# A change to a kernel

A Trainium2 kernel in raw Bass. Each change is traced through the code before it is run; then its result is given, and at the end why.

## The inputs

The reference program's inputs, by name, type and shape:

~~~text
L0_attn_x: float32 [4, 512, 512]
L0_attn_Wq: float32 [512, 2048]
L0_attn_Wk: float32 [512, 2048]
L0_attn_Wv: float32 [512, 2048]
L0_attn_Wproj: float32 [2048, 512]
L0_attn_q_rms_w: float32 [128]
L0_attn_k_rms_w: float32 [128]
L0_attn_subln_w: float32 [128]
L0_ffn_w_router: float32 [512, 8]
L0_ffn_w_fc: float32 [8, 512, 512]
L0_ffn_w_proj: float32 [8, 512, 512]
~~~

## The kernel

This version passes the check below. Parts that the changes do not touch are left out, as marked.

~~~python
from contextlib import ExitStack
import numpy as np
import concourse.bass as bass
from concourse import mybir
dt = mybir.dt
F32, F32R = dt.float32, dt.float32r
ALU = mybir.AluOpType
ACT = mybir.ActivationFunctionType
AX = mybir.AxisListType
P = 128
QB = 4
QP = P // QB
B, T, C = 4, 512, 512
H, D = 16, 128
EPS = 1e-5
NT = B * T // P
TB = T // P
CT = C // P
HG = 4
NHG = H // HG
GW = HG * D
MASKED = 1e30
GROUP_SLOPE = 2.0 ** (-HG / 2)
E = 8
F = 512
FT = F // P
SLOT_TILES = 2 * NT + E - 1
REGION_TILES = NT + 1
SPARE_TILE = E * REGION_TILES
X_CLEARED = 2
# ... lines 31 to 36 left out
WB = 24
RAW = 8
# ... lines 39 to 44 left out
def piece(n):
    return (n + NT - 1) % NT * (QB * (NHG + 1)) + (n + NT - 1) // NT
def block_columns(ap):
# ... lines 48 to 58 stand in the diff
def rows_of(ap):
    return ap.rearrange("o p c -> (o p) c")
# ... lines 61 to 67 stand in the diff
    with ctx:
        def sb(name, shape, dtype=F32):
            return ctx.enter_context(nc.sbuf_tensor(name, shape, dtype))
        slopes = sb("slopes", [P, HG])
        qkw = sb("qkw", [P, 2])
        q_scale = sb("q_scale", [P, 1])
        half = sb("half", [P, HG])
# ... lines 75 to 77 left out
        kt_lo = sb("kt_lo", [P, 2, HG, T], F32R)
        vs = sb("vs", [P, 2, TB, GW])
# ... lines 80 to 87 stand in the diff
        prob_t = sb("prob_t", [P, T])
        dist = prob_t
        small = sb("small", [P, 64])
        k_ms, q_ms, y_ms = small[:, 0:4], small[:, 4:8], small[:, 8:12]
        k_r, q_r, y_r = small[:, 24:28], small[:, 28:32], small[:, 32:36]
        least = small[:, 36:40]
        row_sum = small[:, 40:48]
        def ps(name):
            return ctx.enter_context(nc.psum_tensor(name, [P, GW], F32))
        k_ps, q_ps, v_ps = ps("k_ps"), ps("q_ps"), ps("v_ps")
        kt_ps, qt_ps = ps("kt_ps"), out_first
        score_ps, prob_ps, y_ps = ps("score_ps"), ps("prob_ps"), ps("y_ps")
# ... lines 100 to 103 left out
        w_rounded, w_ready = sem("w_rounded"), sem("w_ready")
        x_rounded, x_ready = sem("x_rounded"), sem("x_ready")
        k_projected, q_projected, v_projected = sem("k_projected"), sem("q_projected"), sem("v_projected")
        k_squared, q_squared, y_squared = sem("k_squared"), sem("q_squared"), sem("y_squared")
        k_summed, q_summed, y_summed = sem("k_summed"), sem("q_summed"), sem("y_summed")
        k_rstd, q_rstd, y_rstd = sem("k_rstd"), sem("q_rstd"), sem("y_rstd")
        k_normed, q_normed, y_normed = sem("k_normed"), sem("q_normed"), sem("y_normed")
        k_turned, q_turned = sem("k_turned"), sem("q_turned")
        k_rounded, q_rounded = sem("k_rounded"), sem("q_rounded")
        k_ready, q_ready, v_ready = sem("k_ready"), sem("q_ready"), sem("v_ready")
        scored, logits_ready, probs_ready = sem("scored"), sem("logits_ready"), sem("probs_ready")
        probs_turned, prob_t_ready = sem("probs_turned"), sem("prob_t_ready")
# ... lines 116 to 121 stand in the diff
        y_slots = slots_y.rearrange("(k p) c -> k p c", p=P)
        block = ctx.enter_context(nc.Block())
        its = NHG * B
        def w_block(group_parity, m, c):
            return group_parity * 3 * CT + m * CT + c
        def raw_block(it, m):
            return ((it + 1) % 2) * CT + m
        FIRST = ((1, 0), (0, CT), (2, 0))
        last_it = its - 1
# ... lines 131 to 137 stand in the diff
                sp.nop(nofuse=True).then_inc(y_stored[b], 16)
            first = w_all[0:CT, :, :].rearrange("c p (m j) -> m p c j", m=3)
            sp.dma_start(x_raw[:, 0, :], x_t[0]).then_inc(x_loaded[0], 16)
            for m, at in FIRST[0:2]:
                if m == 1:
                    for c in range(CT):
                        sp.dma_start(w_raw[:, at + c, :], first[m][:, c, :]).then_inc(k_first[c], 16)
                else:
                    sp.dma_start(w_raw[:, at:at + CT, :], first[m]).then_inc(w_first[m], 16)
# ... lines 147 to 149 left out
            sp.wait_ge(w_ready, CT)
            sp.dma_start(w_raw[:, 0:CT, :], first[2]).then_inc(w_first[2], 16)
            sp.dma_start(x_raw[:, 1, :], x_t[1]).then_inc(x_loaded[1], 16)
            sp.dma_start(dist[:, :], dist_d).then_inc(dist_loaded, 16)
            sp.dma_start(subln[:, :], subln_d).then_inc(early_loaded, 16)
# ... lines 155 to 160 stand in the diff
            def body(it, last):
                sp.wait_ge(w_ready, it * 3 + 3 * (CT - 1) + 1)
# ... lines 163 to 179 stand in the diff
                            .then_inc(x_loaded[i % 2], 16)
# ... lines 181 to 183 left out
                    tiles = slice(n * X_CLEARED, (n + 1) * X_CLEARED) if last else bass.ds(n * X_CLEARED, X_CLEARED)
                    sp.dma_start(x_slots[:, tiles, :], zeros_d.unsqueeze(1).to_broadcast([P, X_CLEARED, C]))\
# ... lines 186 to 191 stand in the diff
            sp.dma_start(x_slots[:, its * TB * X_CLEARED:, :], zeros_d.unsqueeze(1).to_broadcast([P, left, C]))\
                .then_inc(x_cleared, 16)
            body(last_it, True)
            sp.wait_ge(y_stored[0], 16 * (((NHG - 1) * NT + 2) // 2 + 2))
            sp.wait_ge(y_turned, NHG)
            load_blocks(sp, w_raw[:, CT:2 * CT, :], y_scratch, 1, y_loaded[1])
            sp.wait_ge(y_normed, its * TB + 1)
# ... lines 199 to 225 stand in the diff
                nc.scalar.activation(one(vs[:, bass.ds(parity, 1), i, :]), v_ps[:, :], ACT.Copy)\
                    .then_inc(v_ready, 1)
            def round_first(m, at, first=0, last=CT):
                for c in range(first, last):
# ... lines 230 to 233 left out
                    nc.scalar.activation(w_hi[:, w_block(0, m, c), :], w_raw[:, at + c, :], ACT.Copy)\
                        .then_inc(w_rounded, 1)
            def round_y(g):
                act.wait_ge(y_turned, g + 1)
                nc.scalar.activation(yt_hi[:, g, :], turned[g % 2], ACT.Copy, scale=subln[:, 0:1])\
                    .then_inc(yt_rounded, 1)
            def round_last(h):
# ... lines 241 to 270 stand in the diff
                                             bias=least[:, h:h + 1],
                                             accum_out=row_sum[:, (i % 2) * HG + h:(i % 2) * HG + h + 1])\
                            .then_inc(probs_ready, 1)
                    def keep_prob_t(h):
                        act.wait_ge(probs_turned, n * HG + h + 1)
# ... lines 276 to 305 stand in the diff
                    keep_prob_t(2)
# ... lines 307 to 327 stand in the diff
        @block.gpsimd
        def _(pool):
            def rstd(ms, r, summed, ready, count):
                pool.wait_ge(summed, count)
                nc.gpsimd.tensor_tensor(r, ms, half[:, :], ALU.pow).then_inc(ready, 1)
            def rstd_y(count):
                rstd(y_ms, y_r, y_summed, y_rstd, count)
            def rstd_kq(count):
                rstd(k_ms, k_r, k_summed, k_rstd, count)
                rstd(q_ms, q_r, q_summed, q_rstd, count)
# ... lines 338 to 348 stand in the diff
            rstd_y(its * TB + 1)
        @block.vector
# ... lines 351 to 363 stand in the diff
                                        y_r.unsqueeze(1).unsqueeze(3).to_broadcast([P, QB, HG, QP]), ALU.mult)\
                    .then_inc(y_normed, 1)
            def split_x(parity, count):
# ... lines 367 to 388 stand in the diff
            nc.vector.memset(row_sum, 1.0).then_inc(set_up, 1)
            def split_first(s, m, at, first=0, last=CT):
                for c in range(first, last):
                    dve.wait_ge(w_rounded, s * CT + c + 1)
                    blk = w_block(0, m, c)
                    nc.vector.tensor_tensor(w_lo[:, blk, :], w_raw[:, at + c, :], w_hi[:, blk, :],
# ... lines 395 to 419 stand in the diff
                    nc.vector.tensor_scalar(bias[:, h, :], dist[:, :], slopes[:, h:h + 1], None, ALU.mult)\
                        .then_inc(biases_set, 1)
                dve.wait_ge(biases_set, HG)
                dve.nop(nofuse=True)
            def next_biases(hg):
                dve.wait_ge(logits_ready, (hg + 1) * B * TB * HG)
# ... lines 426 to 428 left out
                dve.wait_ge(biases_set, hg * HG + 2 * HG)
                dve.nop(nofuse=True)
            def turn_y(g, tile=0):
                if tile * NHG + g >= 2:
                    dve.wait_ge(yt_ready, tile * NHG + g - 1)
                nc.vector.transpose(turned_columns(turned[g % 2]), w_raw[:, CT + g, :]).then_inc(y_turned, 1)
            def split_y(g):
                dve.wait_ge(yt_rounded, g + 1)
                nc.vector.scalar_tensor_tensor(yt_lo[:, g, :], turned[g % 2], subln[:, 0:1],
                                               yt_hi[:, g, :], ALU.mult, ALU.subtract).then_inc(yt_ready, 1)
            def split_last(h):
                dve.wait_ge(wp_rounded, h + 1)
                blk = proj_block((NHG - 1) * HG + h)
                nc.vector.tensor_tensor(w_lo[:, blk, :], w_raw[:, last_block[h], :], w_hi[:, blk, :],
                                        ALU.subtract).then_inc(wp_ready, 1)
            def body(hg, b, last):
                it = hg * B + b
                for i in range(TB):
                    n = it * TB + i
# ... lines 448 to 453 stand in the diff
                        nc.vector.tensor_tensor_reduce(
                            out=logit[:, 0:width], in0=score_ps[:, 0:width],
# ... lines 456 to 491 stand in the diff
                        dve.wait_ge(y_loaded[1], 16 * QB)
                        turn_y(0, 1)
# ... lines 494 to 507 stand in the diff
                with dve.Fori(0, B) as b:
                    body(hg, b, False)
                next_biases(hg)
# ... lines 511 to 517 stand in the diff
        def _(pe):
            def project(out, m, x_buf, parity, first=0, last=3 * CT):
                for s in range(first, last):
                    c, part = divmod(s, 3)
                    xs = (x_hi, x_hi, x_lo)[part][:, x_buf, c * P:(c + 1) * P]
                    ws = one((w_hi, w_lo, w_hi)[part][:, bass.ds(w_block(parity, m, c), 1), :])
                    mm = nc.tensor.matmul(out[:, :], xs, ws, start=(s == 0), stop=(s == 3 * CT - 1))
                return mm
            def turn(out, src, done):
                for h in range(HG):
                    mm = nc.tensor.transpose(out[:, h * P:(h + 1) * P], src[:, h * D:(h + 1) * D], ident[:, :])
                mm.then_inc(done, 1)
# ... lines 530 to 539 left out
            pe.wait_ge(set_up, 5)
            pe.wait_ge(x_ready, 1)
            project_first(0, k_ps, 0, 1)
            keep_busy(5)
            project_first(0, k_ps, 1, 4).then_inc(k_projected, 1)
            keep_busy(6)
            project_first(1, q_ps).then_inc(q_projected, 1)
            pe.wait_ge(const_loaded, 48)
            pe.wait_ge(k_normed, 1)
# ... lines 549 to 556 stand in the diff
                    pe.wait_ge(wp_ready, HG)
                for h in range(HG):
                    for part in range(3):
                        ys = (yt_hi, yt_hi, yt_lo)[part][:, g, h * P:(h + 1) * P]
                        ws = (w_hi, w_lo, w_hi)[part][:, proj_block(g * HG + h), :]
                        mm = nc.tensor.matmul(out_first[:, :], ys, ws, start=(g == h == part == 0),
                                              stop=(g == NHG - 1 and h == HG - 1 and part == 2))
                return mm
            def body(it, last):
# ... lines 566 to 575 stand in the diff
                                             start=True, stop=True).then_inc(scored, 1)
                            return
                        for part in range(3):
                            qs = (qt_hi, qt_hi, qt_lo)[part][:, h, :]
                            keys = one((kt_hi, kt_lo, kt_hi)[part][:, bass.ds(now, 1), h, 0:width])
# ... lines 581 to 597 left out
                    if i == 0:
                        pe.wait_ge(k_first_kept, it + 1)
                    else:
# ... lines 601 to 642 stand in the diff
                        project_y(3).then_inc(projected, 1)
            with pe.Fori(0, last_it) as it:
                body(it, False)
            body(last_it, True)
    def wait_for_y(engine):
        engine.wait_ge(y_stored[0], 16 * (its * TB // 2 + 2))
        engine.wait_ge(y_stored[1], 16 * (its * TB // 2 + 1))
# ... lines 650 to 660 left out
def mixture_phase(nc, sem, y_scratch, subln, out_first, seam, wait_for_y, x_d, w_experts,
                   x1_now, slot_now, x_cleared, zeros, slots_x, slots_g, slots_y, y_cleared, out_d, tables, shared,
                  x_nat, turned, route_tables, const_loaded, x_loaded):
    ident, w_raw, w_hi, w_lo, x1, slot, we_split, raw_loaded, dispatched, gates_sent = shared
    end_i, n_tiles, bases, owner, from_tile, tables_known = tables
    y_turned, yt_rounded, yt_ready, projected, wp_loaded, wp_rounded, wp_ready, y_loaded = seam
    ctx = ExitStack()
    with ctx:
        def sb(name, shape, dtype=F32):
            return ctx.enter_context(nc.sbuf_tensor(name, shape, dtype))
        w_r, before, experts, run, floors, tiles, past = route_tables
# ... lines 672 to 679 left out
        half = sb("half2", [P, 1])
# ... lines 681 to 689 left out
        logits = sb("logits", [P, E])
# ... lines 691 to 726 left out
        set_up = sem("p_set_up")
        summed, stats_done = sem("res_summed"), sem("stats_done")
# ... lines 729 to 766 left out
            def round_y(g, count, s):
                act.wait_ge(y_turned, count)
                if s is not None and g == NHG - 1:
                    act.wait_ge(projected, s + 1)
                elif s is not None:
                    act.wait_ge(group_projected, (s - 1) * (NHG - 1) + g + 1)
                nc.scalar.activation(yt_hi[:, g, :], turned[g % 2], ACT.Copy, scale=subln[:, 0:1])\
                    .then_inc(yt_rounded, 1)
# ... lines 775 to 851 left out
            def turn_y(src, g, split):
                dve.wait_ge(yt_ready, split)
                nc.vector.transpose(turned_columns(turned[g % 2]), src[:, g, :]).then_inc(y_turned, 1)
            def split_y(g, count):
                dve.wait_ge(yt_rounded, count)
                nc.vector.scalar_tensor_tensor(yt_lo[:, g, :], turned[g % 2], subln[:, 0:1],
                                               yt_hi[:, g, :], ALU.mult, ALU.subtract).then_inc(yt_ready, 1)
# ... lines 859 to 1039 left out
            def project(b, g):
                for h in range(HG):
                    for part in range(3):
                        ys = (yt_hi, yt_hi, yt_lo)[part][:, g, h * P:(h + 1) * P]
                        ws = (w_hi, w_lo, w_hi)[part][:, proj_block(g * HG + h), :]
                        mm = nc.tensor.matmul(out_ps[b][:, :], ys, ws, start=(g == h == part == 0),
                                              stop=(g == NHG - 1 and h == HG - 1 and part == 2))
                return mm
# ... lines 1048 to 1083 left out
        WT = CT + FT
# ... lines 1085 to 1089 left out
        ahead = sb("ahead", [P, E])
# ... lines 1091 to 1128 left out
        def slot_steps(engine, slot_step, first=0):
# ... lines 1130 to 1259 left out
            def round_x(b, count):
                act.wait_ge(xs_turned, count)
                nc.scalar.activation(xt_hi[:, b, :], xt_ps[b][:, :], ACT.Copy).then_inc(xt_rounded, 1)
# ... lines 1263 to 1310 left out
            def split_x(b, count):
                dve.wait_ge(xt_rounded, count)
                nc.vector.tensor_tensor(xt_lo[:, b, :], xt_ps[b][:, :], xt_hi[:, b, :], ALU.subtract)\
                    .then_inc(xt_ready, 1)
            def square(b, count):
                dve.wait_ge(relu_done, count)
                nc.vector.tensor_tensor(hid[:, b, :], relu[:, :], relu[:, :], ALU.mult).then_inc(hid_ready, 1)
# ... lines 1318 to 1502 left out
        def _(pe):
# ... lines 1504 to 1509 stand in the diff
    ctx = ExitStack()
    with ctx:
        def sem(name):
            return ctx.enter_context(nc.semaphore(name))
        def sb(name, shape, dtype=F32):
            return ctx.enter_context(nc.sbuf_tensor(name, shape, dtype))
        w_raw = sb("w_raw", [P, RAW, GW])
        w_hi = sb("w_hi", [P, WB, GW], F32R)
        w_lo = sb("w_lo", [P, WB, GW], F32R)
        ident = sb("ident", [P, P])
# ... lines 1520 to 1536 stand in the diff
            for t in range(2):
                sp.dma_start(x_nat[t], a["x"].rearrange("(t p) c -> t p c", p=P)[t]).then_inc(x_loaded[t], 16)
        def load_route_consts(sp):
            sp.dma_start(w_r, a["w_router"].rearrange("(c p) e -> p c e", p=P)).then_inc(const_loaded, 16)
            for dst, name in zip((before, experts, run, floors, tiles), ("before", "experts", "bases", "floors", "tiles")):
                sp.dma_start(dst, a[name]).then_inc(const_loaded, 16)
        early_loaded = sem("early_loaded")
        x_cleared, y_cleared = sem("x_cleared"), sem("y_cleared")
        out_first = ctx.enter_context(nc.psum_tensor("out_first", [P, GW], F32))
        seam = (sem("y_turned"), sem("yt_rounded"), sem("yt_ready"), sem("projected"), sem("wp_loaded"),
                sem("wp_rounded"), sem("wp_ready"), [sem("y_loaded0"), sem("y_loaded1")])
# ... lines 1548 to 1554 stand in the diff
                  sb("n_tiles", [P, E]),
                  sb("bases", [P, E]),
                  sb("owner", [P, SLOT_TILES], dt.int32),
                  sb("from_tile", [P, SLOT_TILES], dt.int32),
# ... lines 1559 to 1568 left out
def layout(inputs):
# ... lines 1570 to 1574 left out
    def rows(v):
# ... lines 1576 to 1580 left out
    experts = np.concatenate([np.asarray(inputs["L0_ffn_w_fc"]).reshape(E, CT, P, F),
                              np.asarray(inputs["L0_ffn_w_proj"]).reshape(E, FT, P, C)], axis=1)
    bases = np.arange(E) * REGION_TILES * P
    floors = bases[:, None] + np.concatenate([[-1], P * np.arange(1, NT)])[None, :]
# ... lines 1585 to 1596 left out
        "tiles": rows(np.repeat(np.arange(SLOT_TILES), E)),
# ... lines 1598 to 1609 left out
~~~

## The check

Each version is built for the chip and then run in the instruction-level simulator with its race detector on. The run must end, and the outputs must be finite and agree with the reference within bounds. A version can fail by a data race, a semaphore race, a deadlock, NaN or inf, wrong values, a read of memory that it has not written, or a refusal by the build. The simulator fills memory that was never written with NaN and refuses most reads of bytes that still belong to an earlier tile.

## Change 1, to the kernel above

~~~diff
--- before.py
+++ after.py
@@ -48,11 +48,12 @@
     return ap.rearrange("p (b h i) -> p b h i", b=QB, h=HG)
 def turned_columns(ap):
     return ap.rearrange("p (h a j) -> p a h j", h=HG, a=QB)
-def load_blocks(sp, dst, y_scratch, tile, done):
+def load_blocks(sp, dst, y_scratch, tile, done, first=0, last=NHG):
     for b in range(QB):
-        at = tile * (QB * (NHG + 1)) + b * (NHG + 1) + 1
-        rows = y_scratch[at:at + NHG, :, :] if isinstance(tile, int) else y_scratch[bass.ds(at, NHG), :, :]
-        sp.dma_start(dst[b * QP:(b + 1) * QP, :, :].rearrange("p g (a c) -> p (g a) c", a=QB),
+        at = tile * (QB * (NHG + 1)) + b * (NHG + 1) + 1 + first
+        n = last - first
+        rows = y_scratch[at:at + n, :, :] if isinstance(tile, int) else y_scratch[bass.ds(at, n), :, :]
+        sp.dma_start(dst[b * QP:(b + 1) * QP, first:last, :].rearrange("p g (a c) -> p (g a) c", a=QB),
                      rows.rearrange("g (a j) c -> j (g a) c", a=QB)).then_inc(done, 16)
 def one(ap):
     return ap.rearrange("p o c -> p (o c)")
@@ -61,7 +62,7 @@
 def attention_phase(nc, sem, x_t, w_all, qk_w, consts, y_scratch, ident, w_raw, w_hi, w_lo, early_loaded, subln_d, subln, yn,
                     w_last, out_first, seam, zeros_d, slots_x, slots_y, x_cleared, y_cleared, kept, early):
     ident_d, dist_d, slopes_d = consts
-    x_raw, kn, q_store, ksq, qsq = kept
+    x_raw, kq, kq_in, kq_scratch = kept
     load_first_x, load_route_consts = early
     y_turned, yt_rounded, yt_ready, projected, wp_loaded, wp_rounded, wp_ready, y_loaded = seam
     ctx = ExitStack()
@@ -80,8 +81,8 @@
         qt_hi = sb("qt_hi", [P, HG, P], F32R)
         qt_lo = sb("qt_lo", [P, HG, P], F32R)
         kt_first = sb("kt_first", [P, HG, P])
-        ysq = sb("ysq", [P, HG, D + 1])
-        qn, qt_first = q_store[:, 0:GW], q_store[:, P:P + GW].rearrange("p (h t) -> p h t", h=HG)
+        sq = sb("sq", [P, HG, D + 2])
+        kq_sq, y_sq, squares = sq[:, :, 0:D + 1], sq[:, :, 1:D + 2], sq[:, :, 1:D + 1]
         bias = sb("bias", [P, HG, T])
         logit = sb("logit", [P, T])
         prob = sb("prob", [P, T])
@@ -116,6 +117,7 @@
         y_done = sem("y_done")
         k_first_kept = sem("k_first_kept")
         y_stored = [sem("y_stored0"), sem("y_stored1")]
+        kq_stored, kq_loaded = sem("kq_stored"), sem("kq_loaded")
         set_up, scale_set, biases_set = sem("set_up"), sem("scale_set"), sem("biases_set")
         fill_set, dist_loaded = sem("fill_set"), sem("dist_loaded")
         x_slots = slots_x.rearrange("(k p) c -> p k c", p=P)
@@ -131,7 +133,12 @@
         LAST_STEP = its * TB - 1
         turned = (x_raw[:, 0, :], x_raw[:, 1, :])
         yt_hi, yt_lo = kt_hi[:, 0, :, :], kt_lo[:, 0, :, :]
-        last_block = (CT - 1, 0, 1, 2)
+        last_block = (0, 1, 2, CT - 1)
+        kn, qn = kq_in[:, 0:GW], kq_in[:, GW:2 * GW]
+        kt, qt = w_raw[:, CT - 1, :], w_raw[:, 2 * CT - 1, :]
+        qt_first = qt.rearrange("p (h t) -> p h t", h=HG)
+        kq_parts = kq[:, :].rearrange("p (b m h i) -> p m h b i", b=QB, m=2, h=HG)
+        in_parts = kq_in[:, :].rearrange("p (a m h i) -> p m a h i", a=QB, m=2, h=HG)
         @block.sync
         def _(sp):
             for b in range(2):
@@ -155,6 +162,22 @@
             for n in (2, 3):
                 sp.wait_ge(x_ready, n - 1)
                 sp.dma_start(x_raw[:, n % 2, :], x_t[n]).then_inc(x_loaded[n % 2], 16)
+            def store_kq(t):
+                sp.wait_ge(k_normed, t + 1)
+                sp.wait_ge(q_normed, t + 1)
+                sp.nop(nofuse=True)
+                sp.wait_ge(kq_loaded, (t - 1) * (16 * QB))
+                sp.dma_start(kq_scratch, kq[:, :]).then_inc(kq_stored, 16)
+            def load_kq(t):
+                sp.wait_ge(kq_stored, t * 16)
+                sp.nop(nofuse=True)
+                sp.wait_ge(k_turned, t)
+                sp.wait_ge(q_turned, t)
+                rows = kq_scratch.rearrange("(a j) (b c) -> b j a c", a=QB, b=QB)
+                for b in range(QB):
+                    sp.dma_start(kq_in[b * QP:(b + 1) * QP, :].rearrange("p (a c) -> p a c", a=QB), rows[b])\
+                        .then_inc(kq_loaded, 16)
+            store_kq(1)
             def store_y(n, b):
                 sp.dma_start(y_scratch[bass.ds(piece(n), QB, NHG + 1), :, :].rearrange("b t c -> t b c"),
                              yn[:, b, :].rearrange("p (b c) -> p b c", b=QB)).then_inc(y_stored[b], 16)
@@ -163,17 +186,23 @@
                 sp.dma_start(w_raw[:, bass.ds(raw_block(it, 0), 3), :].rearrange("p m j -> p (m j)"),
                              rows_of(w_all[bass.ds(it + CT, 1), :, :])).then_inc(w_loaded, 16)
                 for i in range(TB):
-                    if last:
+                    if last and i == TB - 1:
+                        sp.wait_ge(k_ready, its * TB)
+                        sp.wait_ge(q_ready, its * TB)
+                        load_blocks(sp, w_raw[:, CT:2 * CT, :], y_scratch, 0, early_loaded, NHG - 1, NHG)
+                        sp.dma_start(w_raw[:, last_block[i], :], w_last[:, i, :]).then_inc(wp_loaded, 16)
+                    else:
+                        load_kq(it * TB + i + 1)
+                    if last and i >= 1:
                         sp.wait_ge(w_ready, last_it * 3 + 3 * CT + i)
-                        sp.dma_start(w_raw[:, last_block[i], :], w_last[:, i, :]).then_inc(wp_loaded, 16)
+                        sp.dma_start(w_raw[:, last_block[i - 1], :], w_last[:, i - 1, :]).then_inc(wp_loaded, 16)
                     if last and i == TB - 1:
-                        sp.wait_ge(q_summed, its * TB)
-                        sp.wait_ge(q_turned, its * TB)
                         load_first_x(sp)
                         load_route_consts(sp)
-                    if last and i == 1:
+                    if last and i == 0:
                         sp.wait_ge(y_stored[1], 16 * (((NHG - 1) * NT + 1) // 2 + 2))
-                        load_blocks(sp, w_raw[:, CT:2 * CT, :], y_scratch, 0, early_loaded)
+                        sp.wait_ge(w_ready, last_it * 3 + 3 * CT)
+                        load_blocks(sp, w_raw[:, CT:2 * CT, :], y_scratch, 0, early_loaded, 0, NHG - 1)
                     if not last:
                         sp.wait_ge(x_ready, it * TB + i + 3)
                         sp.dma_start(x_raw[:, i % 2, :], rows_of(x_t[bass.ds((it * TB + i + 4) % NT, 1), :, :]))\
@@ -186,6 +215,8 @@
                         .then_inc(x_cleared, 16)
                     sp.dma_start(y_slots[n] if last else rows_of(y_slots[bass.ds(n, 1), :, :]), zeros_d)\
                         .then_inc(y_cleared, 16)
+                    if not (last and i >= TB - 2):
+                        store_kq(it * TB + i + 2)
             with sp.Fori(0, last_it) as it:
                 body(it, False)
             left = SPARE_TILE + 1 - its * TB * X_CLEARED
@@ -199,27 +230,30 @@
             store_y(its * TB, 0)
         @block.scalar
         def _(act):
-            def square(out, src, projected, count, done):
+            def square(src, projected, count, done, summed, last_sum):
                 act.wait_ge(projected, count)
-                nc.scalar.activation(out[:, :, 0:D], src[:, :].rearrange("p (h d) -> p h d", h=HG), ACT.Square,
+                if last_sum is not None:
+                    act.wait_ge(summed, last_sum)
+                nc.scalar.activation(squares, src[:, :].rearrange("p (h d) -> p h d", h=HG), ACT.Square,
                                      scale=float(D) ** -0.5).then_inc(done, 1)
-            def square_y(count):
+            def square_y(count, summed, last_sum):
                 if count is not None:
                     act.wait_ge(y_done, count)
-                nc.scalar.activation(ysq[:, :, 0:D].rearrange("p h (b i) -> p b h i", b=QB), block_columns(y_ps[:, :]),
+                act.wait_ge(summed, last_sum)
+                nc.scalar.activation(squares.rearrange("p h (b i) -> p b h i", b=QB), block_columns(y_ps[:, :]),
                                      ACT.Square, scale=float(D) ** -0.5).then_inc(y_squared, 1)
             def round_x(parity, loaded):
                 act.wait_ge(x_loaded[parity], loaded)
                 nc.scalar.activation(x_hi[:, parity, :], x_raw[:, parity, :], ACT.Copy).then_inc(x_rounded, 1)
-            def round_k(parity, i, count):
+            def round_k(parity, i, count, src):
                 act.wait_ge(k_turned, count)
                 nc.scalar.activation(
                     kt_hi[:, bass.ds(parity, 1), :, i * P:(i + 1) * P].rearrange("p a h t -> p (a h) t"),
-                    kt_ps[:, :].rearrange("p (h t) -> p h t", h=HG), ACT.Copy).then_inc(k_rounded, 1)
-            def round_q(i, count):
+                    src.rearrange("p (h t) -> p h t", h=HG), ACT.Copy).then_inc(k_rounded, 1)
+            def round_q(i, count, src):
                 act.wait_ge(q_turned, count)
                 out = qt_first if i == 0 else qt_hi[:, :, :]
-                nc.scalar.activation(out, qt_ps[:, :].rearrange("p (h t) -> p h t", h=HG),
+                nc.scalar.activation(out, src.rearrange("p (h t) -> p h t", h=HG),
                                      ACT.Copy, scale=q_scale[:, 0:1]).then_inc(q_rounded, 1)
             def keep_v(parity, i, count):
                 act.wait_ge(v_projected, count)
@@ -241,30 +275,35 @@
                 nc.scalar.activation(w_hi[:, proj_block((NHG - 1) * HG + h), :], w_raw[:, last_block[h], :], ACT.Copy)\
                     .then_inc(wp_rounded, 1)
             act.wait_ge(set_up, 1)
-            for sq in (ksq, qsq):
-                nc.scalar.activation(sq[:, :, D], half[:, :], ACT.Copy, scale=-2 * EPS).then_inc(set_up, 1)
+            nc.scalar.activation(sq[:, :, 0], half[:, :], ACT.Copy, scale=-2 * EPS).then_inc(set_up, 2)
             round_x(0, 16)
             round_first(*FIRST[0])
-            square(ksq, k_ps, k_projected, 1, k_squared)
+            square(k_ps, k_projected, 1, k_squared, None, None)
             round_first(*FIRST[1])
             round_first(*FIRST[2], 0, 1)
-            square(qsq, q_ps, q_projected, 1, q_squared)
+            square(q_ps, q_projected, 1, q_squared, k_summed, 1)
             round_first(*FIRST[2], 1, 3)
-            round_k(0, 0, 1)
+            round_k(0, 0, 1, kt_ps[:, :])
             round_first(*FIRST[2], 3, 4)
             round_x(1, 16)
             act.wait_ge(scale_set, 2)
-            round_q(0, 1)
+            round_q(0, 1, qt_ps[:, :])
+            square(k_ps, k_projected, 2, k_squared, q_summed, 1)
             keep_v(0, 0, 1)
+            round_x(0, 32)
+            square(q_ps, q_projected, 2, q_squared, k_summed, 2)
+            keep_v(0, 1, 2)
             act.wait_ge(set_up, 5)
-            nc.scalar.activation(ysq[:, :, D], row_sum[:, 4:8], ACT.Square, scale=EPS ** 0.5)
-            square_y(None)
+            nc.scalar.activation(sq[:, :, D + 1], row_sum[:, 4:8], ACT.Square, scale=EPS ** 0.5)
+            square_y(None, q_summed, 2)
             def body(it, last):
                 for i in range(TB):
                     n = it * TB + i
                     width = P * (i + 1)
                     nxt, nxt_i = (it % 2, i + 1) if i < TB - 1 else ((it + 1) % 2, 0)
+                    far, far_i = (it % 2, i + 2) if i < TB - 2 else ((it + 1) % 2, i + 2 - TB)
                     ahead = not (last and i == TB - 1)
+                    projects = not (last and i >= TB - 2)
                     def softmax(h):
                         act.wait_ge(logits_ready, n * HG + h + 1)
                         nc.scalar.activation(prob[:, 0:width], logit[:, 0:width], ACT.Exp, scale=-1.0,
@@ -276,30 +315,29 @@
                         nc.scalar.activation(prob_t[:, 0:width], prob_ps[:, 0:width], ACT.Copy)\
                             .then_inc(prob_t_ready, 1)
                     softmax(0)
-                    if ahead:
-                        square(ksq, k_ps, k_projected, n + 2, k_squared)
+                    if projects:
+                        square(k_ps, k_projected, n + 3, k_squared, y_summed, n + 1)
                     keep_prob_t(0)
-                    if not (last and i >= 2):
-                        round_x(i % 2, it * 32 + 16 * (i // 2 + 2))
+                    if not (last and i >= 1):
+                        round_x((i + 1) % 2, it * 32 + 16 * ((i + 3) // 2 + 1))
                     softmax(1)
-                    if ahead:
-                        square(qsq, q_ps, q_projected, n + 2, q_squared)
-                    else:
-                        act.wait_ge(early_loaded, 16 + 16 * QB)
-                        round_y(2)
+                    if projects:
+                        square(q_ps, q_projected, n + 3, q_squared, k_summed, n + 3)
                     keep_prob_t(1)
                     if not ahead:
                         round_y(3)
-                    if i < 3:
+                    for m in ((0, 1), (2,), (), ())[i]:
                         act.wait_ge(w_loaded, it * 16 + 16)
                         nc.scalar.activation(
-                            one(w_hi[:, bass.ds(w_block((it // CT + 1) % 2, i, it % CT), 1), :]),
-                            one(w_raw[:, bass.ds(raw_block(it, i), 1), :]), ACT.Copy).then_inc(w_rounded, 1)
+                            one(w_hi[:, bass.ds(w_block((it // CT + 1) % 2, m, it % CT), 1), :]),
+                            one(w_raw[:, bass.ds(raw_block(it, m), 1), :]), ACT.Copy).then_inc(w_rounded, 1)
                     softmax(2)
+                    if last and i == TB - 3:
+                        round_y(0)
                     if last and i == TB - 2:
-                        round_y(0)
+                        round_y(2)
                     if ahead:
-                        round_k(nxt, nxt_i, n + 2)
+                        round_k(nxt, nxt_i, n + 2, kt)
                     else:
                         act.wait_ge(wp_loaded, 16 * HG)
                         round_last(0)
@@ -307,21 +345,23 @@
                     if not ahead:
                         round_last(1)
                     softmax(3)
-                    if last and i == TB - 2:
+                    if last and i == TB - 3:
                         round_y(1)
-                    if ahead:
-                        round_q(nxt_i, n + 2)
-                    else:
+                    if i > 0 and ahead:
+                        round_q(nxt_i, n + 2, qt)
+                    elif not ahead:
                         round_last(2)
                     keep_prob_t(3)
-                    if ahead:
-                        keep_v(nxt, nxt_i, n + 2)
-                    else:
+                    if i == 0:
+                        round_q(nxt_i, n + 2, qt)
+                    if projects:
+                        keep_v(far, far_i, n + 3)
+                    if not ahead:
                         round_last(3)
                     now_half = slice((i % 2) * HG, (i % 2 + 1) * HG)
                     act.wait_ge(probs_ready, n * HG + HG)
-                    nc.scalar.activation(ysq[:, :, D], row_sum[:, now_half], ACT.Square, scale=EPS ** 0.5)
-                    square_y(n + 1)
+                    nc.scalar.activation(sq[:, :, D + 1], row_sum[:, now_half], ACT.Square, scale=EPS ** 0.5)
+                    square_y(n + 1, q_summed if projects else y_summed, n + 3 if projects else n + 1)
             with act.Fori(0, last_it) as it:
                 body(it, False)
             body(last_it, True)
@@ -338,11 +378,12 @@
             def body(it, last):
                 for i in range(TB):
                     rstd_y(it * TB + i + 1)
-                    if not (last and i == TB - 1):
-                        rstd_kq(it * TB + i + 2)
+                    if not (last and i >= TB - 2):
+                        rstd_kq(it * TB + i + 3)
             nc.gpsimd.memset(logit[:, 0:P], 0.0).then_inc(fill_set, 1)
             pool.wait_ge(set_up, 5)
             rstd_kq(1)
+            rstd_kq(2)
             with pool.Fori(0, last_it) as it:
                 body(it, False)
             body(last_it, True)
@@ -351,13 +392,23 @@
         def _(dve):
             def heads(ap):
                 return ap.rearrange("p (h d) -> p h d", h=HG)
-            def row_means(sq, ms, squared, count, done):
+            def row_means(terms, ms, squared, count, done):
                 dve.wait_ge(squared, count)
-                nc.vector.tensor_reduce(ms, sq[:, :, :], AX.X, ALU.add).then_inc(done, 1)
+                nc.vector.tensor_reduce(ms, terms, AX.X, ALU.add).then_inc(done, 1)
             def normalise(out, src, r, ready, count, done):
                 dve.wait_ge(ready, count)
                 nc.vector.tensor_tensor(heads(out), heads(src[:, :]),
                                         r.unsqueeze(2).to_broadcast([P, HG, D]), ALU.mult).then_inc(done, 1)
+            def normalise_part(m, src, r, ready, count, done):
+                dve.wait_ge(ready, count)
+                dve.wait_ge(kq_stored, (count - 2) * 16)
+                nc.vector.tensor_tensor(kq_parts[:, m], src[:, :].rearrange("p (h b i) -> p h b i", h=HG, b=QB),
+                                        r.unsqueeze(2).unsqueeze(3).to_broadcast([P, HG, QB, QP]), ALU.mult)\
+                    .then_inc(done, 1)
+            def turn_part(m, out, t, ready, done):
+                dve.wait_ge(kq_loaded, t * (16 * QB))
+                dve.wait_ge(ready, t)
+                nc.vector.transpose(turned_columns(out), in_parts[:, m]).then_inc(done, 1)
             def normalise_y(out, count):
                 dve.wait_ge(y_rstd, count)
                 nc.vector.tensor_tensor(block_columns(out), block_columns(y_ps[:, :]),
@@ -367,22 +418,22 @@
                 dve.wait_ge(x_rounded, count)
                 nc.vector.tensor_tensor(x_lo[:, parity, :], x_raw[:, parity, :], x_hi[:, parity, :],
                                         ALU.subtract).then_inc(x_ready, 1)
-            def split_q(i, count):
+            def split_q(i, count, src):
                 dve.wait_ge(q_rounded, count)
                 if i == 0:
                     dve.nop(nofuse=True).then_inc(q_ready, 1)
                     return
-                nc.vector.scalar_tensor_tensor(qt_lo[:, :, :].rearrange("p h t -> p (h t)"), qt_ps[:, :], q_scale[:, 0:1],
+                nc.vector.scalar_tensor_tensor(qt_lo[:, :, :].rearrange("p h t -> p (h t)"), src, q_scale[:, 0:1],
                                                qt_hi[:, :, :].rearrange("p h t -> p (h t)"), ALU.mult, ALU.subtract)\
                     .then_inc(q_ready, 1)
-            def keep_first_k(count):
+            def keep_first_k(count, src):
                 dve.wait_ge(k_rounded, count)
-                nc.vector.tensor_copy(kt_first[:, :, :].rearrange("p h t -> p (h t)"), kt_ps[:, :]).then_inc(k_first_kept, 1)
-            def split_k(parity, i, count):
+                nc.vector.tensor_copy(kt_first[:, :, :].rearrange("p h t -> p (h t)"), src).then_inc(k_first_kept, 1)
+            def split_k(parity, i, count, src):
                 dve.wait_ge(k_rounded, count)
                 hi, lo = (t[:, bass.ds(parity, 1), :, i * P:(i + 1) * P].rearrange("p a h t -> p (a h) t")
                           for t in (kt_hi, kt_lo))
-                nc.vector.tensor_tensor(lo, kt_ps[:, :].rearrange("p (h t) -> p h t", h=HG), hi, ALU.subtract)\
+                nc.vector.tensor_tensor(lo, src.rearrange("p (h t) -> p h t", h=HG), hi, ALU.subtract)\
                     .then_inc(k_ready, 1)
             nc.vector.memset(half[:, :], -0.5).then_inc(set_up, 1)
             nc.vector.memset(y_ps[:, :], 0.0).then_inc(set_up, 1)
@@ -395,25 +446,31 @@
                                             ALU.subtract).then_inc(w_ready, 1)
             split_x(0, 1)
             split_first(0, *FIRST[0])
-            row_means(ksq, k_ms, k_squared, 1, k_summed)
+            row_means(kq_sq, k_ms, k_squared, 1, k_summed)
             split_first(1, *FIRST[1])
-            normalise(kn[:, :], k_ps, k_r, k_rstd, 1, k_normed)
+            normalise(kn, k_ps, k_r, k_rstd, 1, k_normed)
             split_first(2, *FIRST[2], 0, 1)
-            row_means(qsq, q_ms, q_squared, 1, q_summed)
+            row_means(kq_sq, q_ms, q_squared, 1, q_summed)
             dve.wait_ge(const_loaded, 48)
             nc.vector.tensor_tensor(q_scale[:, :], qkw[:, 0:1], qkw[:, 1:2], ALU.mult).then_inc(scale_set, 1)
             dve.wait_ge(scale_set, 1)
             nc.vector.tensor_scalar(q_scale[:, :], q_scale[:, :], -float(D) ** -0.5, None, ALU.mult)\
                 .then_inc(scale_set, 1)
             split_first(2, *FIRST[2], 1, 2)
-            normalise(qn[:, :], q_ps, q_r, q_rstd, 1, q_normed)
+            normalise(qn, q_ps, q_r, q_rstd, 1, q_normed)
             split_first(2, *FIRST[2], 2, 3)
-            keep_first_k(1)
+            keep_first_k(1, kt_ps[:, :])
             split_first(2, *FIRST[2], 3, 4)
             split_x(1, 2)
-            split_k(0, 0, 1)
+            split_k(0, 0, 1, kt_ps[:, :])
             dve.wait_ge(scale_set, 2)
-            split_q(0, 1)
+            split_q(0, 1, qt_ps[:, :])
+            row_means(kq_sq, k_ms, k_squared, 2, k_summed)
+            split_x(0, 3)
+            normalise_part(1, k_ps, k_r, k_rstd, 2, k_normed)
+            row_means(kq_sq, q_ms, q_squared, 2, q_summed)
+            normalise_part(0, q_ps, q_r, q_rstd, 2, q_normed)
+            dve.wait_ge(w_ready, 3 * CT)
             dve.wait_ge(dist_loaded, 16)
             def set_biases():
                 for h in range(HG):
@@ -448,6 +505,7 @@
                     width = P * (i + 1)
                     nxt, nxt_i = (it % 2, i + 1) if i < TB - 1 else ((it + 1) % 2, 0)
                     ahead = not (last and i == TB - 1)
+                    projects = not (last and i >= TB - 2)
                     def logits(h):
                         dve.wait_ge(scored, n * HG + h + 1)
                         dve.nop(nofuse=True)
@@ -456,36 +514,45 @@
                             in1=bias[:, h, T - width:T], scale=1.0, scalar=3e38,
                             op0=ALU.add, op1=ALU.min, accum_out=least[:, h:h + 1]).then_inc(logits_ready, 1)
                     logits(0)
-                    row_means(ysq, y_ms, y_squared, n + 1, y_summed)
+                    row_means(y_sq, y_ms, y_squared, n + 1, y_summed)
                     dve.wait_ge(y_stored[i % 2], it * 32 + 16 * (i // 2 + 1))
                     normalise_y(yn[:, i % 2, :], n + 1)
-                    if ahead:
-                        row_means(ksq, k_ms, k_squared, n + 2, k_summed)
+                    if projects:
+                        row_means(kq_sq, k_ms, k_squared, n + 3, k_summed)
                     logits(1)
-                    if ahead:
-                        normalise(kn[:, :], k_ps, k_r, k_rstd, n + 2, k_normed)
-                    if last and i == TB - 2:
+                    if projects:
+                        normalise_part(1, k_ps, k_r, k_rstd, n + 3, k_normed)
+                    if not ahead:
+                        dve.wait_ge(early_loaded, 16 + 32 * QB)
+                        turn_y(3)
+                    if not (last and i >= 1):
+                        split_x((i + 1) % 2, n + 4)
+                    if projects:
+                        row_means(kq_sq, q_ms, q_squared, n + 3, q_summed)
+                    if last and i == TB - 3:
                         dve.wait_ge(early_loaded, 16 + 16 * QB)
                         turn_y(0)
+                    if last and i == TB - 2:
+                        turn_y(2)
+                    logits(2)
+                    if projects:
+                        normalise_part(0, q_ps, q_r, q_rstd, n + 3, q_normed)
                     if not ahead:
-                        turn_y(2)
-                        turn_y(3)
-                    if not (last and i >= 2):
-                        split_x(i % 2, n + 3)
+                        split_y(3)
+                    if last and i == TB - 3:
+                        turn_y(1)
                     if ahead:
-                        row_means(qsq, q_ms, q_squared, n + 2, q_summed)
-                    logits(2)
-                    if ahead:
-                        normalise(qn[:, :], q_ps, q_r, q_rstd, n + 2, q_normed)
-                    else:
-                        split_y(2)
-                        split_y(3)
-                    if last and i == TB - 2:
-                        turn_y(1)
+                        turn_part(1, kt, n + 1, k_ready, k_turned)
+                    if i > 0 and ahead:
+                        turn_part(0, qt, n + 1, q_ready, q_turned)
                     logits(3)
-                    if last and i == TB - 2:
+                    if i == 0:
+                        turn_part(0, qt, n + 1, q_ready, q_turned)
+                    if last and i == TB - 3:
                         split_y(0)
                         split_y(1)
+                    if last and i == TB - 2:
+                        split_y(2)
                     if not ahead:
                         for h in range(HG):
                             split_last(h)
@@ -494,14 +561,14 @@
                         turn_y(1, 1)
                     if ahead:
                         if nxt_i == 0:
-                            keep_first_k(n + 2)
-                        split_k(nxt, nxt_i, n + 2)
-                        split_q(nxt_i, n + 2)
-                    if i < 3:
-                        dve.wait_ge(w_rounded, it * 3 + 3 * CT + i + 1)
-                        blk = w_block((hg + 1) % 2, i, b)
+                            keep_first_k(n + 2, kt)
+                        split_k(nxt, nxt_i, n + 2, kt)
+                        split_q(nxt_i, n + 2, qt)
+                    for m in ((0, 1), (2,), (), ())[i]:
+                        dve.wait_ge(w_rounded, it * 3 + 3 * CT + m + 1)
+                        blk = w_block((hg + 1) % 2, m, b)
                         nc.vector.tensor_tensor(
-                            one(w_lo[:, bass.ds(blk, 1), :]), one(w_raw[:, bass.ds(raw_block(it, i), 1), :]),
+                            one(w_lo[:, bass.ds(blk, 1), :]), one(w_raw[:, bass.ds(raw_block(it, m), 1), :]),
                             one(w_hi[:, bass.ds(blk, 1), :]), ALU.subtract).then_inc(w_ready, 1)
             set_biases()
             with dve.Fori(0, NHG - 1) as hg:
@@ -511,7 +578,7 @@
             with dve.Fori(0, B - 1) as b:
                 body(NHG - 1, b, False)
             body(NHG - 1, B - 1, True)
-            row_means(ysq, y_ms, y_squared, its * TB + 1, y_summed)
+            row_means(y_sq, y_ms, y_squared, its * TB + 1, y_summed)
             dve.wait_ge(y_stored[0], 16 * (its * TB // 2 + 1))
             normalise_y(yn[:, 0, :], its * TB + 1)
         @block.tensor
@@ -549,8 +616,13 @@
             turn(kt_ps, kn, k_turned)
             project_first(2, v_ps, 0, 2)
             pe.wait_ge(q_normed, 1)
-            turn(qt_ps, qn[:, :], q_turned)
+            turn(qt_ps, qn, q_turned)
             project_first(2, v_ps, 2, 4).then_inc(v_projected, 1)
+            pe.wait_ge(x_ready, 2)
+            project(k_ps, 1, 1, 0).then_inc(k_projected, 1)
+            project(q_ps, 0, 1, 0).then_inc(q_projected, 1)
+            pe.wait_ge(v_ready, 1)
+            project(v_ps, 2, 1, 0).then_inc(v_projected, 1)
             def project_y(g):
                 pe.wait_ge(yt_ready, g + 1)
                 if g == NHG - 1:
@@ -566,10 +638,11 @@
                 for i in range(TB):
                     n = it * TB + i
                     now = it % 2
-                    xb = (i + 1) % 2
-                    wp = (it // B) % 2 if i < TB - 1 else ((it + 1) // B) % 2
+                    xb = i % 2
+                    wp = (it // B) % 2 if i < TB - 2 else ((it + 1) // B) % 2
                     width = P * (i + 1)
                     ahead = not (last and i == TB - 1)
+                    projects = not (last and i >= TB - 2)
                     def score(h):
                         if i == 0:
                             nc.tensor.matmul(score_ps[:, 0:width], qt_first[:, h, :], kt_first[:, h, :],
@@ -601,42 +674,38 @@
                         pe.wait_ge(k_ready, n + 1)
                     pe.wait_ge(q_ready, n + 1)
                     score(0)
-                    if ahead:
-                        pe.wait_ge(x_ready, n + 2)
-                        if i == TB - 1:
+                    if projects:
+                        pe.wait_ge(x_ready, n + 3)
+                        pe.wait_ge(k_normed, n + 2)
+                        if i == TB - 2:
                             pe.wait_ge(w_ready, it * 3 + (CT + 1) * 3)
                         project(k_ps, 1, xb, wp).then_inc(k_projected, 1)
+                    elif ahead:
+                        project_y(0)
                     else:
-                        project_y(0)
+                        project_y(2)
                     turn_probs(0)
                     score(1)
-                    if ahead:
+                    if projects:
+                        pe.wait_ge(q_normed, n + 2)
                         project(q_ps, 0, xb, wp).then_inc(q_projected, 1)
-                    else:
+                    elif ahead:
                         project_y(1)
-                    pe.wait_ge(v_ready, n + 1)
+                    pe.wait_ge(v_ready, n + 2 if ahead else n + 1)
                     pe.wait_ge(y_normed, n + 1)
                     attend(0)
                     turn_probs(1)
                     score(2)
-                    if ahead:
-                        pe.wait_ge(k_normed, n + 2)
-                        if i == 0:
-                            pe.wait_ge(k_ready, n + 1)
-                        turn(kt_ps, kn, k_turned)
+                    if projects:
                         project(v_ps, 2, xb, wp, 0, 4)
                     attend(1)
                     turn_probs(2)
                     score(3)
-                    if ahead:
+                    if projects:
                         project(v_ps, 2, xb, wp, 4, 8)
-                        pe.wait_ge(q_normed, n + 2)
-                        turn(qt_ps, qn[:, :], q_turned)
-                    else:
-                        project_y(2)
                     attend(2)
                     turn_probs(3)
-                    if ahead:
+                    if projects:
                         project(v_ps, 2, xb, wp, 8, 12).then_inc(v_projected, 1)
                     attend(3).then_inc(y_done, 1)
                     if not ahead:
@@ -1504,6 +1573,7 @@
             slots_tensor(pe, *route_tensor(pe))
 def build(nc, a, out_d):
     y_scratch = nc.dram_tensor("y_scratch", [NT * QB * (NHG + 1), P, P], F32).ap()
+    kq_scratch = nc.dram_tensor("kq_scratch", [P, 2 * GW], F32).ap()
     slots_x = nc.dram_tensor("slots_x", [(SPARE_TILE + 1) * P, C], F32).ap()
     slots_g = nc.dram_tensor("slots_g", [(SPARE_TILE + 1) * P, 1], F32).ap()
     slots_y = nc.dram_tensor("slots_y", [NHG * NT * P, C], F32).ap()
@@ -1520,17 +1590,14 @@
         subln = sb("subln", [P, 1])
         x1_now = sb("x1_now", [P, 2, C])
         x_raw = sb("x_raw", [P, 2, CT * P])
-        kn = sb("kn", [P, GW])
-        q_store = sb("q_store", [P, GW + P])
-        squares = sb("squares", [P, 2, HG * (D + 1)])
-        ksq, qsq = (squares[:, b, :].rearrange("p (h d) -> p h d", h=HG) for b in range(2))
-        x_nat = (kn[:, :], q_store[:, 0:C])
-        before, tiles = squares[:, 0, 0:P], squares[:, 0, P:P + SLOT_TILES * E]
-        at = P + SLOT_TILES * E
-        w_r = squares[:, 0, at:at + CT * E].rearrange("p (c e) -> p c e", c=CT)
-        experts, run = squares[:, 0, at + CT * E:at + CT * E + E], squares[:, 0, at + CT * E + E:at + CT * E + 2 * E]
-        floors = squares[:, 1, 0:E * NT]
-        past = squares[:, 1, E * NT:E * NT + SLOT_TILES * E].rearrange("p (k e) -> p k e", e=E)
+        kq = sb("kq", [P, 2 * GW])
+        kq_in = sb("kq_in", [P, 2 * GW])
+        x_nat = (kq[:, 0:C], kq[:, C:2 * C])
+        widths = (P, SLOT_TILES * E, CT * E, E, E, E * NT, SLOT_TILES * E)
+        starts = [sum(widths[:j]) for j in range(len(widths))]
+        before, tiles, w_r, experts, run, floors, past = (kq_in[:, s:s + w] for s, w in zip(starts, widths))
+        w_r = w_r.rearrange("p (c e) -> p c e", c=CT)
+        past = past.rearrange("p (k e) -> p k e", e=E)
         const_loaded = sem("p_const_loaded")
         x_loaded = [sem("xn_loaded0"), sem("xn_loaded1")]
         def load_first_x(sp):
@@ -1548,7 +1615,7 @@
         wait_for_y = attention_phase(nc, sem, a["x_t"], a["w_all"], a["qk_w"], (a["ident"], a["dist"], a["slopes"]),
                                      y_scratch, ident, w_raw, w_hi, w_lo, early_loaded, a["subln_w"], subln, x1_now,
                                      a["w_last"], out_first, seam, a["zeros"], slots_x, slots_y, x_cleared, y_cleared,
-                                     (x_raw, kn, q_store, ksq, qsq), (load_first_x, load_route_consts))
+                                     (x_raw, kq, kq_in, kq_scratch), (load_first_x, load_route_consts))
         slot_now = sb("slot_now", [P, 2, 2], dt.uint32)
         zeros = sb("zeros", [P, C])
         tables = (sb("end_i", [P, E], dt.int32),
~~~

### Trace

1. The diff in order.
 - `load_blocks` takes a group range.
 - `kept` becomes `kq`, `kq_in`, `kq_scratch`.
 - One `sq` [P, HG, 130] replaces `ksq`, `qsq`, `ysq`.
 - New semaphores `kq_stored`, `kq_loaded`.
 - `kt`, `qt`, `qt_first` now lie in `w_raw` blocks 3 and 7; `last_block` is reordered.
 - SP gains `store_kq` and `load_kq`, and the last trip's loads move.
 - ACT and DVE project-side work runs one tile further ahead; turning moves from PE to a DRAM round trip plus DVE transpose.
 - Weight rounding goes (0,1),(2,) by step.
 - PE projects tile n+2 and spreads `project_y` over two steps.
 - `build` re-cuts the shared storage.

2. Round-trip layout. `kq_parts` views columns as (b m h i), 4·2·4·32 = 1024. `rows[b]` is [32, 4, 256] and matches the destination quadrant b as (a c). So partition 32b+j of `kq_in` holds token 32a+j, dim 32b+i, at column (a, m, h, i). The 32×32 transpose puts it at partition 32b+i, column (h, a, j) by `turned_columns`. That is dim by token, as the PE turn gave. Input and output are both [P, 4, 4, 32]. The VectorE page of the Trainium skill limits the transpose to 32×32 blocks, which this layout supplies.

3. Round-trip semaphores. `store_kq(1)` needs `k_normed` and `q_normed` 2, both from the DVE prologue. At n=0 `load_kq(1)` waits `kq_stored` 16 and both turns at 1 (PE prologue). `store_kq(2)` needs `kq_loaded` 64 and norms 3.
 - `normalise_part(.., 3)` waits `kq_stored` 16, so the store has read `kq` before it is overwritten.
 - At n=30: load 31 waits `kq_stored` 496 and turns 31; DVE wrote turn 31 at n=29.
 - Last: `store_kq(63)` at n=61, `load_kq(63)` at n=62, turn 64 there.
 - Can a partial DMA count meet a wait? Four loads share `kq_loaded`, but every wait is for the full 64t, and load t+1 needs both turns t+1, each of which waited for 64t. Only one store is in flight. This follows the DMA page's rule on full counts.

4. Does `kt` overwrite weights or live data? Block 3 last held the first v weights; `dve.wait_ge(w_ready, 3 * CT)` precedes the first `turn_part`. The per-trip DMA writes blocks 0..2 or 4..6 only. Each later turn waits `k_ready` t, so `round_k`, `keep_first_k` and `split_k` have finished.

5. Does `qt_first` collide, since PE scores from it at i=0? The prologue's `round_q` writes block 7 after `q_turned` 1, which follows `q_projected` and the split of all q weights. At i=0 the next turn is held until after `logits(3)`, which waits `scored` n·4+4, so all four reads are over. ACT then writes `qt_hi`, whose scores ended in the previous step. At i=3 the scaling is elementwise on the same addresses, and `q_ready` follows `q_rounded`.

6. `sq` sharing. k/q use columns 0..128, y uses 1..129, squares 1..128. `square(k)` waits `y_summed` n+1, `square(q)` waits `k_summed` n+3, `square_y` waits `q_summed` n+3. Each is produced earlier in the same DVE step: y before `logits(1)`, k before `logits(1)`, q before `logits(2)`. In the two last steps column D+1 is written before the `y_summed` wait; however `softmax(3)` has waited `logits_ready` from a DVE operation behind that reduction, on a strict FIFO. `set_up` remains 3+2=5. Is the increment of 2 legal? The Trainium skill gives compute increments as 1. The kernel's `sp.nop(...).then_inc(y_stored[b], 16)` shows only that the builder accepts another amount on a nop; a small doubt remains.

7. x pipeline. At step n ACT rounds tile n+3 in buffer (i+1)%2; i=0 waits 32, the second load there, and i=1 waits 48, the third. SP loads tile n+4 after `x_ready` n+3. `x_hi` of that buffer was last read for tile n+1, closed by the preceding step's `keep_v` count n+2. PE reads tile n+2 after `x_ready` n+3. At n=60 the tile is 63, the last.

8. Prologue order. PE projects the second k after `x_ready` 2, with `k_normed` 1 already met; q has `q_normed` 1, v waits `v_ready` 1. ACT reaches `square(k,2)`, then `keep_v(0,0,1)`, so v can go on. DVE sums k, splits x 3 (`round_x(0,32)` is before `square(q,2)`), normalises k, sums q. `rstd_kq(2)` on Pool matches. No cycle.

9. Body waits. k projection waits `k_normed` n+2, q projection `q_normed` n+2, v `v_ready` n+2: all from step n-1. DVE `normalise_part(n+3)` needs store n+1, issued by SP at the end of step n-1 after load n; that load needs the turns of n-2. ACT `round_k` follows `softmax(2)` and DVE turns after `logits(2)`. At i=0 q turns after `logits(3)` and ACT rounds after `keep_prob_t(3)`. No circular wait.

10. Weights. At i=2 PE waits `w_ready` 3·it+15; it=3 gives 24, produced at i=0 (two) and i=1 (one), before parity 1 is first read. The old parity was last read two steps before its first overwrite, and ACT has passed those `v_projected` counts.

11. Last trip loads. At i=0 blocks 4..6 are filled after `w_ready` 57 = 12+45, all of trip 14. `early_loaded` is 16+64 = 80, then 144 after group 3. Group 3 goes to block 7 and `w_last[3]` to block 3 only after `k_ready` and `q_ready` 64. Blocks 0,1,2 wait 58, 59, 60, matching m=0,1,2. `y_turned`/`yt_ready` run 0,1 at i=1, 2 at i=2, 3 at i=3; `turn_y(3)` needs `yt_ready` 2, already there. `turned` buffers hold tiles 62 and 63, split by n=59 and n=60. `yt_hi` uses parity 0 while trip 15 uses parity 1.

12. Does `project_y(0)` at n=62 read an unfinished block? `yt_ready` 1 and `q_ready` 63 precede the split of m=2 at i=1. If groups 0..2 map to m=0..2, group 0 needs only m=0, done at i=0. `proj_block` is defined in lines left out, so this is not settled. `project_y(1)` follows `turn_probs(0)`, and `project_y(2)` is at i=3.

13. Shared storage. Route tables total 128+184+32+8+8+128+184 = 672 of 1024 columns. `load_first_x` writes `kq` after SP has seen `kq_stored` 63·16; route constants write `kq_in` after both readies reach 64. Shared SBUF shrinks (2184 to 2048 words) and the attention part grows 4 words, a net reduction.

14. No fault follows from the printed lines. The riskiest new access is the `qt` transpose over `qt_first`, closed by its place behind `logits(3)` at i=0. Residual doubt lies with the hidden `proj_block` order and the increment of 2. The forecast is that the version passes.

Verdict before the run: it passes the check (chance of passing: 80 in 100).

### Result

The version passed the check.

## Why change 1 passed

A near version failed with a data race:

~~~text
RaceCondition: Single-core race (core 0)
READ(w_hi) without proper synchronization with prior op WRITE(w_hi) which is Activation instruction #1103, but this READ is only synchronized with Activation instructions through #1102.
Prior Instruction I-923 : ACT Activation wait:S[wp_loaded]>=64 out=[dt.float32r@w_hi_set+6144:[[12288, 128], [1, 512]]] in=[dt.float32@w_raw_set:[[4096, 128], [1, 512]], 0, 1, 0] func=ActivationFunctionType.Copy  update:S[wp_rounded]++1
[cut]
~~~

From that version to this one:

~~~diff
--- before.py
+++ after.py
@@ -166,8 +166,10 @@
                 sp.wait_ge(k_normed, t + 1)
                 sp.wait_ge(q_normed, t + 1)
+                sp.nop(nofuse=True)
                 sp.wait_ge(kq_loaded, (t - 1) * (16 * QB))
                 sp.dma_start(kq_scratch, kq[:, :]).then_inc(kq_stored, 16)
             def load_kq(t):
                 sp.wait_ge(kq_stored, t * 16)
+                sp.nop(nofuse=True)
                 sp.wait_ge(k_turned, t)
                 sp.wait_ge(q_turned, t)
@@ -349,6 +351,4 @@
                         round_q(nxt_i, n + 2, qt)
                     elif not ahead:
-                        round_last(2)
-                    else:
                         round_last(2)
                     keep_prob_t(3)
~~~

The easiest count to break is `wp_rounded`. `split_last(h)` waits only `wp_rounded, h + 1`, so every increment must belong to one of the four final `round_last` calls. The line that keeps this right is `elif not ahead:` before `round_last(2)`: the call runs only in the last step, after `act.wait_ge(wp_loaded, 16 * HG)`.

The near version added an `else` with the same call. That branch runs at i == 0 of all 16 trips and adds 16 increments before `round_last(0)`, so the waits for 1 to 4 are already met.

The message names `round_last(0)`: it waits `S[wp_loaded]>=64`, reads `w_raw` at offset 0 (`last_block[0]`), and writes `w_hi+6144`, block 12. The reader is cut; likely it is `split_last(0)` on the vector engine. It is still ordered after `softmax(2)` through `probs_ready`, `turn_probs(2)`, `score(3)` and `logits(3)`, which fits "only synchronized with Activation instructions through #1102".

The deciding rule comes from code and message: a counting wait orders a reader only if the increments that can come before the guarded write cannot reach its count.

The remaining risks close too. `kq` is guarded by `kq_stored`, `kq_in` by both turned counts, and `qt_first` by the turn placed behind `logits(3)` at i == 0.

On a chip. No chip run of this version is shown, and a pass in the simulator leaves that open.

The trace in hindsight. The forecast was right. Steps 3 to 6 decided it, by closing the round trip and the shared `qt` and `sq`.

Step 13 is false: "128+184+32+8+8+128+184 = 672". `SLOT_TILES` is 2·16+8−1 = 39, so those tables take 312 each and the sum is 928, still within 1024. Step 10 is false: "two steps before its first overwrite". The last read is at n=13 and the overwrite at n=16, three steps.

No step counted `wp_rounded`, the count the near version broke. Step 12 rested on the left-out `proj_block`; the pass settles that doubt in the simulator, and shows that the builder accepts the increment of 2 on `set_up`.

To carry over. When calls move between the branches of an unrolled loop, count how often each call that increments a semaphore runs over all trips. Compare the increments that can come before the guarded call with the smallest count its waiter uses.
